# A change to a kernel

A Trainium2 kernel in raw Bass. Each change is traced through the code before it is run; then its result is given, and at the end why.

## The inputs

From the reference program:

~~~python
kernel_name = 'mk_perceiver_d2_seqx_r8_0f4fdb'
~~~

The reference program's inputs, by name, type and shape:

~~~text
x: float32 [1, 64, 128]
ctx_1024: float32 [1, 6272, 128]
mask_Bx1xSxS2_ik1: int32 [1, 1, 64, 6272]
L0_xattn_w_q: float32 [128, 128]
L0_xattn_w_kv: float32 [256, 128]
L0_xattn_w_out: float32 [128, 128]
L0_xattn_b_out: float32 [128]
L0_attn_wq_w: float32 [128, 128]
L0_attn_wq_b: float32 [128]
L0_attn_wk_w: float32 [128, 128]
L0_attn_wk_b: float32 [128]
L0_attn_wv_w: float32 [128, 128]
L0_attn_wv_b: float32 [128]
L0_ffn_gate_w: float32 [8, 128]
L0_ffn_gate_b: float32 [8]
L0_ffn_w1: float32 [8, 512, 128]
L0_ffn_b1: float32 [8, 512]
L0_ffn_w2: float32 [8, 128, 512]
L0_ffn_b2: float32 [8, 128]
L1_xattn_Wq: float32 [128, 128]
L1_xattn_bq: float32 [128]
L1_xattn_Wk: float32 [128, 128]
L1_xattn_bk: float32 [128]
L1_xattn_Wv: float32 [128, 128]
L1_xattn_bv: float32 [128]
L1_xattn_Wo: float32 [128, 128]
L1_xattn_bo: float32 [128]
L1_attn_Wqkv: float32 [128, 384]
L1_attn_bqkv: float32 [384]
L1_attn_Wout: float32 [128, 128]
L1_attn_bout: float32 [128]
L1_ffn_gate_w: float32 [128, 16]
L1_ffn_gate_b: float32 [16]
L1_ffn_ew1: float32 [16, 128, 256]
L1_ffn_ew3: float32 [16, 128, 256]
L1_ffn_ew2: float32 [16, 256, 128]
L1_ffn_sw1: float32 [2, 128, 256]
L1_ffn_sw3: float32 [2, 128, 256]
L1_ffn_sw2: float32 [2, 256, 128]
~~~

## The kernel

This version passes the check below. Parts that the changes do not touch are left out, as marked.

~~~python
from contextlib import ExitStack
import numpy as np
import concourse.bass as bass
from concourse import mybir
F32 = mybir.dt.float32
BF16 = mybir.dt.bfloat16
I32 = mybir.dt.int32
U32 = mybir.dt.uint32
ALU = mybir.AluOpType
ACT = mybir.ActivationFunctionType
AX = mybir.AxisListType
D = 128
L = 64
NH = 16
HD = D // NH
NP = NH // 2
S = 6272
T = 128
CT = 7
C = CT * T
NC = S // C
NT = S // T
HC = C // 2
# ... lines 24 to 26 left out
TERMS = [(0, 0), (1, 0), (0, 1), (1, 1), (0, 2), (2, 0)]
NR = len(TERMS) * 2 * HD
NS = NR + 3
MASKED = -float(2 ** 30)
E0, H0 = 8, 512
K0 = H0 // 128
E1, H1 = 16, 256
K1 = H1 // 128
NSH = 2
NE1 = E1 + NSH
CAP = 10
NOT_ASSIGNED = -1e30
MATS = {}
# ... lines 40 to 45 left out
ROWS = {}
# ... lines 47 to 52 left out
CONS = {}
_at = 0
for _n, _w in (("ident", D), ("head", NH), ("qsel", 6), ("cos2", HD), ("nsin", HD // 2), ("sin", HD // 2), ("iota", E1),
               ("bk1", 1), ("b1", E0 * K0)):
    CONS[_n] = (_at, _at + _w)
    _at += _w
# ... lines 59 to 65 stand in the diff
            return ctx.enter_context(nc.sbuf_tensor(name, shape, dt))
        def sem(name):
            return ctx.enter_context(nc.semaphore(name))
        mats = sb("mats", [128, NMAT])
        rows = sb("rows", [1, NROW])
        cons = sb("cons", [128, NCON])
        mat = {n: mats[:, a:b] for n, (a, b) in MATS.items()}
        row = {n: rows[0:1, a:b] for n, (a, b) in ROWS.items()}
# ... lines 74 to 80 stand in the diff
        shift_pick = sb("shift_pick", [128, 3, NS], BF16)
        w12 = sb("w12", [128, E0 * H0 + E0 * K0 * D])
        w1 = w12[:, 0:E0 * H0].rearrange("p (e h) -> p e h", e=E0)
        w2 = w12[:, E0 * H0:].rearrange("p (e d) -> p e d", d=D)
        w2s = w12[:, 0:NE1 * K1 * D].rearrange("p (e d) -> p e d", d=D)
        x = sb("x", [L, D])
        bn = sb("bn", [L, 6])
        mu_var = sb("mu_var", [L, 2])
        var_eps = sb("var_eps", [L, 1])
        rstd = sb("rstd", [L, 1])
# ... lines 91 to 98 stand in the diff
        qb1 = sb("qb1", [NR, NP * L], BF16)
        qb2 = sb("qb2", [NR, NP * L], BF16)
        qb3 = sb("qb3", [NR, NP * L], BF16)
        scratch = sb("scratch", [128, 3 * NH * L])
        qr1 = scratch[0:NR, 0:NP * L]
        qr2 = scratch[0:NR, NP * L:2 * NP * L]
        q_sb = scratch[0:L, 2 * NP * L:2 * NP * L + NP * NR].rearrange("p (u t r) -> p u t r", u=NP, t=len(TERMS))
# ... lines 106 to 112 left out
        mpart = sb("mpart", [128, 3, NP], BF16)
        mdiag = scratch[:, 0:3 * NP * 64].bitcast(BF16).rearrange("p (k u m) -> p k u m", k=3, u=NP)
        probs = sb("probs", [128, 2, NH * L])
# ... lines 116 to 121 stand in the diff
        mask_max = sb("mask_max", [128, NC])
        row_open = sb("row_open", [L, 2])
        o_sb = sb("o_sb", [128, 4 * L])
        rec = sb("rec", [L, NH])
# ... lines 126 to 135 left out
        lg = sb("lg", [L, E1])
# ... lines 137 to 140 left out
        h0 = probs[:, :, :].rearrange("p a b -> p (a b)").rearrange("p (b e k l) -> p b e k l", b=4, e=2, k=K0)
        sm = sb("sm", [L, 8])
        sc = sb("sc", [L, E1])
        gb1_all = sb("gb1_all", [L, E1])
        wm = sb("wm", [L, E1])
# ... lines 146 to 149 left out
        gT = sb("gT", [E1, L])
# ... lines 151 to 156 left out
        PS = ctx.enter_context(nc.psum_tensor("PS", [128, 8, 512], F32))
        x_in_sem = sem("x_loaded")
        cons_in_sem = sem("cons_loaded")
        first_mats_sem = sem("first_mats_loaded")
        mats_sem = sem("mats_loaded")
        w0_sem = sem("mlp0_loaded")
        w1_sem = sem("mlp1_loaded")
        ctx_in = [sem("ctx_in_even"), sem("ctx_in_odd")]
        ks_in = [sem("kstack_in_even"), sem("kstack_in_odd")]
        raw_in = [sem("mask_raw_in_even"), sem("mask_raw_in_odd")]
        mc_in = [sem("mask_in_even"), sem("mask_in_odd")]
        out_sem = sem("out_stored")
        const_ready = sem("const_ready")
        dve_step = sem("dve_step")
        var_ready, rstd_ready, xn_ready = sem("var_ready"), sem("rstd_ready"), sem("xn_ready")
        xnT_ps, xnT_ready = sem("xnT_ps"), sem("xnT_ready")
        q_ps, q_ready, qrep_ps, qb1_ready, qstack_ready = (sem(n) for n in
            ("q_ps", "q_ready", "qrep_ps", "qb1_ready", "qstack_ready"))
        k_ps, kf_ready, k1_ready, kr_ready, k2_ready, k3_ready = (sem(n) for n in
            ("k_ps", "kf_ready", "k1_ready", "kr_ready", "k2_ready", "k3_ready"))
        a_ps, a_used = sem("a_ps"), sem("a_used")
# ... lines 178 to 184 stand in the diff
            ("qkv_ps", "qk_ready", "qkT_ps", "kbd_ready", "qbd_ready", "srow_ps", "diag_ready", "st_ps", "sp_ready", "sa_pv"))
        g_ps, h_ps, hb_ready, h_ready, y_ps, y_used = (sem(n) for n in
            ("gate_ps", "h_ps", "hb_ready", "h_ready", "y_ps", "y_used"))
        lg_ready, exp_ready, wm_ready, wmT_ps, gT_ready, g1_ps = (sem(n) for n in
            ("lg_ready", "exp_ready", "wm_ready", "wmT_ps", "gT_ready", "gates_ps"))
        m_ps, silu_ready, m_ready, z_ps, z_used = (sem(n) for n in ("m_ps", "silu_ready", "m_ready", "z_ps", "z_used"))
        x_final = sem("x_final")
        ALL, LATER = ((NC + 1) // 2, NC // 2), ((NC - 1) // 2, NC // 2 - 1)
        def ctx_loads(par, ph, half):
            return half + 1 if ph == 0 else ALL[par] + (ph - 1) * LATER[par] + half
# ... lines 195 to 202 stand in the diff
            with eng.Fori(0, (NC - 3) // 2) as i:
                step(2 * i + 1, 1, i)
                step(2 * i + 2, 0, i + 1)
            step(NC - 2, 1, NC // 2 - 1)
            step(NC - 1, 0, NC // 2)
        def over_later_chunks(eng, step):
            with eng.Fori(1, NC // 2) as i:
# ... lines 210 to 217 left out
        def once(eng, value):
            return value if isinstance(value, int) else eng.snap(value)
        block = ctx.enter_context(nc.Block())
        @block.sync
        def _(sp):
            sp.dma_start(x[:, :], x_in).then_inc(x_in_sem, 16)
            sp.dma_start(cons[:, :], cons_in).then_inc(cons_in_sem, 16)
            sp.dma_start(mats[:, 0:2 * D], mats_in[:, 0:2 * D]).then_inc(first_mats_sem, 16)
            def load_ctx(at, par):
                sp.dma_start(ctx_c[:, par, :], ctx_t[:, bass.ds(at, C)]).then_inc(ctx_in[par], 16)
            load_ctx(0, 0)
            load_ctx(C, 1)
            sp.dma_start(mats[:, 2 * D:], mats_in[:, 2 * D:]).then_inc(mats_sem, 16)
            sp.dma_start(rows[:, :], rows_in).then_inc(mats_sem, 16)
            def restack(at, par, parts=(0, 1, 2)):
                for t, (kp, _) in enumerate(TERMS):
                    if kp in parts:
                        sp.dma_start(kstack[2 * HD * t:2 * HD * (t + 1), par, :, :],
                                     kparts[:, kp, bass.ds(at, C)]).then_inc(ks_in[par], 16)
            def load_mask(at, par):
# ... lines 238 to 247 stand in the diff
                    ahead = once(sp, (c + 2) * C)
                    split = once(sp, c + (NC * l + 1))
                    scored = once(sp, NP * c + (NC * NP * l - NP + 1))
                    if not isinstance(c, int) or c + 2 < NC:
                        sp.wait_ge(k_ps, split)
                        load_ctx(ahead, par)
                    if l:
                        if known(c, 0):
                            sp.wait_ge(mask_ready, NC)
# ... lines 257 to 261 left out
                    if known(c, 0):
                        if l:
                            sp.wait_ge(s_ps, NT)
                    else:
                        sp.wait_ge(a_ps, scored)
                    restack(at, par, (0,))
                    settled()
                    sp.wait_ge(k2_ready, split)
                    restack(at, par, (1,))
                    settled()
                    sp.wait_ge(k3_ready, split)
# ... lines 273 to 280 stand in the diff
                    sp.wait_ge(y_ps, 2)
# ... lines 282 to 287 stand in the diff
                    sp.wait_ge(v_ps, tiles)
# ... lines 289 to 299 stand in the diff
            sp.dma_start(w1s, f1w13[:, 0]).then_inc(w1_sem, 16)
            sp.dma_start(w3s, f1w13[:, 1]).then_inc(w1_sem, 16)
            sp.wait_ge(x_final, 1)
# ... lines 303 to 305 left out
        def _(pool):
            def power(n):
                pool.wait_ge(var_ready, n + 1)
                nc.gpsimd.tensor_tensor(out=rstd[:, :], in0=var_eps[:, :], in1=neg_half[:, :],
                                        op=ALU.pow).then_inc(rstd_ready, 1)
            def split_k(l):
                def step(c, par, half):
                    part = [kparts[:, k, bass.ds(c * C, C)] for k in range(3)]
                    pool.wait_ge(k1_ready, NC * l + c + 1)
                    nc.gpsimd.tensor_tensor(out=kr[:, par, :], in0=kf[:, par, :], in1=part[0],
                                            op=ALU.subtract).then_inc(kr_ready, 1)
                    pool.wait_ge(k2_ready, NC * l + c + 1)
                    nc.gpsimd.tensor_tensor(out=part[2], in0=kr[:, par, :], in1=part[1],
                                            op=ALU.subtract).then_inc(k3_ready, 1)
# ... lines 320 to 329 stand in the diff
                power(n)
        @block.scalar
        def _(act):
            def qb1_copy(l):
                act.wait_ge(qrep_ps, l + 1)
                nc.scalar.activation(qb1[:, :], PS[0:NR, 6, :], ACT.Copy).then_inc(qb1_ready, 1)
            def split_k(l):
                def step(c, par, half):
                    act.wait_ge(k_ps, NC * l + c + 1)
                    src = PS[:, 0:2, 0:HC]
                    dst = kf[:, par, :].rearrange("p (h c) -> p h c", h=2)
                    if l:
                        nc.scalar.activation(dst, src, ACT.Identity, bias=con["bk1"]).then_inc(kf_ready, 1)
                    else:
                        nc.scalar.activation(dst, src, ACT.Copy).then_inc(kf_ready, 1)
                    act.wait_ge(kf_ready, NC * l + c + 1)
                    nc.scalar.activation(kparts[:, 0, bass.ds(c * C, C)], kf[:, par, :], ACT.Copy).then_inc(k1_ready, 1)
                    act.wait_ge(kr_ready, NC * l + c + 1)
                    nc.scalar.activation(kparts[:, 1, bass.ds(c * C, C)], kr[:, par, :], ACT.Copy).then_inc(k2_ready, 1)
                return step
            def shift(l):
                act.wait_ge(shift_ps, l + 1)
                nc.scalar.activation(qstack[NR:NS, :, :, :].rearrange("p a b c -> p (a b c)"),
                                     PS[NR:NS, 0:2, :].rearrange("p a b -> p (a b)"),
                                     ACT.Copy).then_inc(shift_ready, 1)
            def exps(l):
                def step(c, par, half):
# ... lines 357 to 366 stand in the diff
                act.wait_ge(st_ps, s + 1)
                nc.scalar.activation(probs[0:L, 0, :], PS[0:L, 0:2, :].rearrange("p a b -> p (a b)"),
                                     ACT.Exp, scale=SCALE).then_inc(sp_ready, 1)
            split_k(0)(0, 0, 0)
            qb1_copy(0)
            over_chunks(act, split_k(0), first=False)
            shift(0)
            exps(0)
# ... lines 375 to 382 stand in the diff
                                     ACT.Relu).then_inc(h_ready, 1)
            qb1_copy(1)
# ... lines 385 to 387 left out
            sa_exp(1)
            act.wait_ge(lg_ready, 1)
            nc.scalar.activation(sc[:, :], lg[:, :], ACT.Exp, bias=sm[:, 0:1], accum_out=sm[:, 1:2]).then_inc(exp_ready, 1)
# ... lines 391 to 397 left out
        def _(dve):
            count = [0]
            def link(ins):
                count[0] += 1
                ins.then_inc(dve_step, 1)
                dve.wait_ge(dve_step, count[0])
            def layernorm(n):
# ... lines 405 to 408 left out
                nc.vector.tensor_scalar(xn[:, :], x[:, :], mu_var[:, 0:1], rstd[:, 0:1], ALU.subtract,
                                        ALU.mult).then_inc(xn_ready, 1)
                dve.wait_ge(xnT_ps, n + 1)
                nc.vector.tensor_copy(xnT[:, :], PS[:, 7, 0:L]).then_inc(xnT_ready, 1)
            def queries(l):
                dve.wait_ge(q_ps, l + 1)
                src = PS[0:L, 7, 0:D].rearrange("p (u r) -> p u r", u=NP)
                nc.vector.tensor_copy(q_sb, src[:, :, None, :].to_broadcast([L, NP, len(TERMS), 2 * HD])).then_inc(q_ready, 1)
# ... lines 417 to 424 left out
                for part, src in ((1, qb2), (2, qb3)):
                    for hh in range(2):
# ... lines 427 to 433 left out
                        ins = nc.vector.scalar_tensor_tensor(out=o, in0=a, scalar=qsel[0:NR, 2 * part + hh:2 * part + hh + 1],
                                                             in1=b, op0=ALU.mult, op1=ALU.add)
                    if part == 1:
                        link(ins)
                    else:
                        ins.then_inc(qstack_ready, 1)
# ... lines 440 to 446 stand in the diff
                        scores = PS[:, 2 + 2 * (u % 2):4 + 2 * (u % 2), 0:HC]
                        if l:
                            dve.wait_ge(a_used, n - 1)
                            nc.vector.tensor_tensor_reduce(
                                out=masked_out[:, u % 2, :].rearrange("p (h c) -> p h c", h=2), in0=scores,
                                in1=mask_c[:, par, :].rearrange("p (h c) -> p h c", h=2), scale=1.0,
                                scalar=run_max[:, 1 - par, u:u + 1], op0=ALU.add, op1=ALU.max,
# ... lines 454 to 461 left out
            def shift_parts(l):
                dve.wait_ge(a_used, NC * NP * (l + 1))
                if l:
                    link(nc.vector.tensor_scalar(negm[:, :], run_max[:, 0, :], -1.0, None, ALU.mult))
                else:
                    link(nc.vector.tensor_reduce(out=negm[:, :], in_=row_max[:, :, :].rearrange("p c u -> p u c"),
                                                 axis=AX.X, op=ALU.max, negate=True))
# ... lines 469 to 471 left out
                link(nc.vector.tensor_tensor(out=mpart[:, 2, :], in0=negm_r1[:, :], in1=mpart[:, 1, :], op=ALU.subtract))
                for part in range(3):
# ... lines 474 to 489 stand in the diff
                        dve.wait_ge(v_ps, NT * l + t + 1)
# ... lines 491 to 502 stand in the diff
                nc.vector.tensor_copy(o_sb[:, :], PS[:, 4, 0:4 * L]).then_inc(osb_ready, 1)
                dve.wait_ge(oT_ps, f + 1)
                base = PS[0:L, 7, 0:1]
                p0 = base.ap[0]
                def view(off, dims):
                    return bass.AP(tensor=base.tensor, offset=base.offset + off, ap=[[p0[0], p0[1]]] + dims)
# ... lines 509 to 514 left out
                nc.vector.tensor_tensor(out=ao[:, 12 * HD:].rearrange("p (j d) -> p j d", d=HD),
                                        in0=view(3 * 128, [[32, 4], [1, HD]]),
                                        in1=rec[:, 12:16, None].to_broadcast([L, 4, HD]), op=ALU.mult).then_inc(ao_ready, 1)
# ... lines 518 to 522 left out
            def self_attention(s):
                dve.wait_ge(qkv_ps, s + 1)
                if s == 0:
                    src = PS[0:L, 0, 0:2 * D].rearrange("p (h d) -> p h d", d=HD)
# ... lines 527 to 543 left out
                nc.vector.tensor_tensor(out=kbd[:, :, :], in0=qkT[:, 1, None, :].to_broadcast(full),
                                        in1=con["head"][:, :, None].to_broadcast(full), op=ALU.mult).then_inc(kbd_ready, 1)
                nc.vector.tensor_tensor(out=qbd[:, :, :], in0=qkT[:, 0, None, :].to_broadcast(full),
                                        in1=con["head"][:, :, None].to_broadcast(full), op=ALU.mult).then_inc(qbd_ready, 1)
                dve.wait_ge(srow_ps, s + 1)
                link(nc.vector.tensor_reduce(out=sa_negm[:, :], in_=PS[0:L, 2:4, :].rearrange("p a (h l) -> p (a h) l", l=L),
                                             axis=AX.X, op=ALU.max, negate=True))
                nc.vector.tensor_tensor(out=sa_diag[:, :, :], in0=sa_negm[:, :, None].to_broadcast([L, NH, L]),
                                        in1=ident[0:L, None, 0:L].to_broadcast([L, NH, L]),
                                        op=ALU.mult).then_inc(diag_ready, 1)
            def mlp0():
                dve.wait_ge(g_ps, 1)
# ... lines 556 to 561 left out
                for b in range(E0 // 2):
                    dve.wait_ge(h_ps, b + 1)
                    for e in range(2):
                        nc.vector.tensor_tensor(
                            out=h0[:, b, e, :, :],
                            in0=PS[:, 1 + b, 256 * e:256 * e + 256].rearrange("p (k l) -> p k l", k=K0),
                            in1=b1[:, 2 * b + e, :, None].to_broadcast([128, K0, L]), op=ALU.add).then_inc(hb_ready, 1)
                for e in range(E0):
                    if e % 4 == 0:
                        dve.wait_ge(y_ps, e // 4 + 1)
                    link(nc.vector.scalar_tensor_tensor(out=x[:, :], in0=PS[0:L, 5 + e // 4, D * (e % 4):D * (e % 4 + 1)],
# ... lines 573 to 580 stand in the diff
                link(nc.vector.scalar_tensor_tensor(out=sc[:, :], in0=sc[:, :], scalar=sm[:, 2:3], in1=gb1_all[:, :],
                                                    op0=ALU.mult, op1=ALU.add))
                link(nc.vector.max(out=top8[:, :], in_=sc[:, :]))
                link(nc.vector.max_index(out=top_i[:, :], in_max=top8[:, :], in_values=sc[:, :]))
                link(nc.vector.tensor_copy(top_f[:, :], top_i[:, :]))
                nc.vector.tensor_scalar(hot[:, 0, :], con["iota"][0:L, :], top_f[:, 0:1], None, ALU.is_equal)
                link(nc.vector.tensor_scalar(hot[:, 1, :], con["iota"][0:L, :], top_f[:, 1:2], None, ALU.is_equal))
# ... lines 588 to 590 left out
                nc.vector.tensor_tensor(out=wm[:, :], in0=wm[:, :], in1=hot[:, 1, :], op=ALU.add).then_inc(wm_ready, 1)
                dve.wait_ge(wmT_ps, 1)
# ... lines 593 to 601 left out
                nc.vector.tensor_tensor(out=gT[:, :], in0=wmT[:, :], in1=cut1[:, :], op=ALU.mult).then_inc(gT_ready, 1)
                dve.wait_ge(g1_ps, 1)
                link(nc.vector.tensor_copy(gates[:, :], PS[0:L, 6, 128:128 + E1]))
                def accumulate(e):
# ... lines 606 to 608 left out
                    ins = nc.vector.scalar_tensor_tensor(out=x[:, :], in0=PS[0:L, 4 + (e // 4) % 2, D * (e % 4):D * (e % 4 + 1)],
                                                         scalar=weight, in1=x[:, :], op0=ALU.mult, op1=ALU.add)
                    if e == E1:
                        ins.then_inc(x_final, 1)
# ... lines 613 to 616 left out
                for b in range(NE1 // 2):
# ... lines 618 to 620 left out
                    nc.vector.tensor_tensor(out=h1[:, b % 2],
                                            in0=PS[:, b % 4, :].rearrange("p (e w k l) -> p e w k l", e=2, w=2, k=K1)[:, :, 1],
                                            in1=act1[:, b % 2], op=ALU.mult).then_inc(m_ready, 1)
                    if b % 2 == 1 and b >= 3:
                        for e in range(2 * (b - 3), 2 * (b - 3) + 4):
                            accumulate(e)
                for e in range(E1 - 4, E1 + 1):
# ... lines 628 to 634 stand in the diff
            link(nc.vector.memset(shift_pick[:, :, :], 0.0))
            for part in range(3):
                nc.vector.memset(shift_pick[:, part, NR + part:NR + part + 1], 1.0)
            nc.vector.memset(run_max[:, :, :], -3.0e38)
            link(nc.vector.memset(vaug[:, :, :, HD:HD + 1], 1.0))
            nc.vector.tensor_copy(valid_ident[:, :], ident[0:L, 0:L]).then_inc(const_ready, 1)
            dve.wait_ge(x_in_sem, 16)
            layernorm(0)
# ... lines 643 to 650 stand in the diff
            finish(0, pv_done, NT)
            add_projected(0)
            layernorm(1)
# ... lines 654 to 656 left out
            link(nc.vector.tensor_tensor(out=x[:, :], in0=x[:, :], in1=ao[:, :], op=ALU.add))
# ... lines 658 to 676 left out
        def _(pe):
            def transposed_norm(n):
                pe.wait_ge(xn_ready, n + 1)
                nc.tensor.transpose(PS[:, 7, 0:L], xn[:, :], ident[0:L, 0:L]).then_inc(xnT_ps, 1)
                pe.wait_ge(xnT_ready, n + 1)
            def with_bias(dst, lhsT, w, bias, signal):
                nc.tensor.matmul(dst, lhsT, w, start=True, stop=False)
                nc.tensor.matmul(dst, ones[0:1, 0:L], bias, start=False, stop=True).then_inc(signal, 1)
            def queries(l):
                if l:
                    with_bias(PS[0:L, 7, 0:D], xnT[:, :], mat["wq1"], row["bq1"], q_ps)
                else:
                    nc.tensor.matmul(PS[0:L, 7, 0:D], xnT[:, :], mat["wq0"], start=True, stop=True).then_inc(q_ps, 1)
                pe.wait_ge(q_ready, l + 1)
                for p in range(NP):
                    ins = nc.tensor.matmul(PS[0:NR, 6, p * L:(p + 1) * L],
                                           q_sb[:, p].rearrange("p t r -> p (t r)"),
                                           valid_ident[:, :], start=True, stop=True)
                ins.then_inc(qrep_ps, 1)
            def project_k(l, c, par, half, piece=0, pieces=1):
                if piece == 0:
                    pe.wait_ge(ctx_in[par], 16 * ctx_loads(par, 2 * l, half))
                    if not known(c, 0) or l:
                        pe.wait_ge(kf_ready, NC * l + c)
                width = C // max(pieces, 2)
                for at in range(C * piece // pieces, C * (piece + 1) // pieces, width):
                    ins = nc.tensor.matmul(PS[:, at // HC, at % HC:at % HC + width], mat[f"wk{l}"],
                                           ctx_c[:, par, at:at + width], start=True, stop=True)
                if piece == pieces - 1:
                    ins.then_inc(k_ps, 1)
            def pass_a(l):
                def step(c, par, half):
                    if known(c, 0):
                        pe.wait_ge(qstack_ready, l + 1)
                    pe.wait_ge(ks_in[par], 16 * len(TERMS) * stack_loads(par, 2 * l, half))
                    for u in range(NP):
                        n = NP * c + u
                        if not isinstance(n, int) or n >= 2:
                            pe.wait_ge(a_used, NC * NP * l + n - 1)
                        for h in range(2):
                            ins = nc.tensor.matmul(PS[:, 2 + 2 * (u % 2) + h, 0:HC],
                                                   qstack[0:NR, u, :, :].rearrange("p a b -> p (a b)"),
                                                   kstack[0:NR, par, u, h * HC:(h + 1) * HC], start=True, stop=True)
                        ins.then_inc(a_ps, 1)
                        if u < PIECES and (not isinstance(c, int) or c + 2 < NC):
# ... lines 722 to 731 stand in the diff
                ins.then_inc(shift_ps, 1)
            def clear_sums():
                nc.tensor.matmul(PS[:, 4, 0:4 * L], zeros[:, 0:128], zeros[:, :], start=True, stop=True)
            def pv(weights, moving, rows_):
                for n, (j, wc, mc, oc) in enumerate(PV):
                    k = wc.stop - wc.start
                    ins = nc.tensor.matmul(PS[32 * j:32 * j + k, 4, oc], weights[:, wc], moving[:, mc],
                                           start=False, stop=True, skip_group_check=True)
                return ins
            def pass_b(l):
                def scores(c, par, half, k):
                    t = c * CT + k
                    b = (par + k) % 2
                    late = not isinstance(t, int) or t >= 2
                    if k == 0:
                        pe.wait_ge(ctx_in[par], 16 * ctx_loads(par, 2 * l + 1, half))
                    if late:
                        pe.wait_ge(v_ready, NT * l + t - 1)
                    nc.tensor.matmul(PS[:, 5 + b, 0:D], ctx_c[:, par, k * T:(k + 1) * T], mat[f"wv{l}"],
# ... lines 751 to 769 stand in the diff
                scores(0, 0, 0, 0)
                def step(c, par, half):
                    for k in range(CT):
                        t = c * CT + k
                        b = (par + k) % 2
                        if k + 1 < CT:
                            scores(c, par, half, k + 1)
                        elif not isinstance(t, int) or t + 1 < NT:
                            scores(c + 1, 1 - par, half + par, 0)
                        pe.wait_ge(v_ready, NT * l + t + 1)
                        pe.wait_ge(p_ready, NT * l + t + 1)
                        pv(vaug[:, b, :, :].rearrange("p h d -> p (h d)"), probs[:, b, :], 128).then_inc(pv_done, 1)
                over_chunks(pe, step)
            def finish(f):
                pe.wait_ge(osb_ready, f + 1)
                for a in range(4):
                    ins = nc.tensor.transpose(PS[0:L, 7, a * 128:(a + 1) * 128], o_sb[:, a * L:(a + 1) * L], ident)
                ins.then_inc(oT_ps, 1)
                pe.wait_ge(ao_ready, f + 1)
            def project_out(n, w, bias):
                nc.tensor.transpose(PS[:, 6, 0:L], ao[:, :], ident[0:L, 0:L]).then_inc(aoT_ps, 1)
                pe.wait_ge(aoT_ready, n + 1)
                with_bias(PS[0:L, 7, 0:D], aoT[:, :], w, bias, proj_ps)
            def self_attention(s):
                with_bias(PS[0:L, 0, 0:3 * D], xnT[:, :], mat[f"wqkv{s}"], row[f"bqkv{s}"], qkv_ps)
                pe.wait_ge(qk_ready, s + 1)
                for a in range(2):
                    ins = nc.tensor.transpose(PS[:, 1, a * L:(a + 1) * L], qk[:, a * D:(a + 1) * D], ident[0:L, 0:L])
                ins.then_inc(qkT_ps, 1)
                pe.wait_ge(kbd_ready, s + 1)
                for h in range(2):
                    ins = nc.tensor.matmul(PS[0:L, 2 + h, :], qkT[:, 0, :],
                                           kbd[:, 8 * h:8 * h + 8, :].rearrange("p a b -> p (a b)"), start=True, stop=True)
                ins.then_inc(srow_ps, 1)
# ... lines 804 to 808 left out
                for h in range(2):
                    ins = nc.tensor.matmul(PS[0:L, h, :], ones[0:L, 0:L],
                                           sa_diag[:, 8 * h:8 * h + 8, :].rearrange("p a b -> p (a b)"), start=False, stop=True)
                ins.then_inc(st_ps, 1)
                clear_sums()
# ... lines 814 to 842 stand in the diff
                        pe.wait_ge(m_ready, b - 3)
                    for e in range(2):
                        for w, ws in enumerate((w1s, w3s)):
                            for k in range(K1):
                                at = 256 * e + 128 * w + k * L
                                ins = nc.tensor.matmul(PS[:, b % 4, at:at + L], ws[:, 2 * b + e, k * 128:(k + 1) * 128],
                                                       xnT[:, :], start=True, stop=True)
                    ins.then_inc(m_ps, 1)
                def down(b):
                    pe.wait_ge(m_ready, b + 1)
                    for e in (2 * b, 2 * b + 1):
                        y = min(e, E1)
                        if e % 4 == 0 and 8 <= e:
                            pe.wait_ge(z_used, e // 4 - 1)
                        for k in range(K1):
                            ins = nc.tensor.matmul(PS[0:L, 4 + (y // 4) % 2, D * (y % 4):D * (y % 4 + 1)],
                                                   h1[:, b % 2, e % 2, k, :], w2s[:, e * K1 + k, :],
                                                   start=(k == 0 and e <= E1), stop=(k == K1 - 1 and e != E1))
# ... lines 861 to 868 stand in the diff
            project_k(0, 0, 0, 0)
            pe.wait_ge(const_ready, 1)
            transposed_norm(0)
            queries(0)
            project_k(0, 1, 1, 0)
            pe.wait_ge(mats_sem, 32)
            nc.tensor.matmul(PS[:, 7, D:2 * D], ones[0:1, :], row["bv1"], start=True, stop=True).then_inc(bv_ps, 1)
            pe.wait_ge(bv_ready, 1)
            pass_a(0)
            shift(0)
            pe.wait_ge(const_ready, 2)
# ... lines 880 to 891 stand in the diff
            queries(1)
            pass_a(1)
# ... lines 894 to 896 left out
            project_out(1, mat["wo1"], row["bo1"])
# ... lines 898 to 903 left out
def constants():
    con = np.zeros((128, CONS["bk1"][0]), np.float32)
    def put(name, a):
        at = CONS[name][0]
# ... lines 908 to 922 left out
def kernel(**inputs):
# ... lines 924 to 933 left out
    rows = np.concatenate([
        a["L0_xattn_b_out"], a["L0_attn_wq_b"], a["L0_attn_wk_b"], a["L0_attn_wv_b"], a["L1_xattn_bq"], a["L1_xattn_bv"],
        a["L1_xattn_bo"], a["L1_attn_bqkv"], a["L1_attn_bout"], a["L0_ffn_gate_b"], a["L1_ffn_gate_b"],
        a["L0_ffn_b2"].reshape(-1)])[None, :]
    cons = np.concatenate([constants(), by_pair(a["L1_xattn_bk"][None, :]).T,
                           a["L0_ffn_b1"].reshape(E0 * K0, 128).T], axis=1)
    arrays = {
# ... lines 941 to 946 stand in the diff
        "f0w1": a["L0_ffn_w1"].transpose(2, 0, 1),
        "f0w2": a["L0_ffn_w2"].reshape(E0, D, K0, 128).transpose(3, 0, 2, 1).reshape(128, E0 * K0, D),
        "f1w13": np.stack([np.concatenate([a["L1_ffn_ew1"], a["L1_ffn_sw1"]]).transpose(1, 0, 2),
                           np.concatenate([a["L1_ffn_ew3"], a["L1_ffn_sw3"]]).transpose(1, 0, 2)], axis=1),
        "f1w2": np.concatenate([a["L1_ffn_ew2"], a["L1_ffn_sw2"]]).reshape(NE1, K1, 128, D)
                .transpose(2, 0, 1, 3).reshape(128, NE1 * K1, D),
# ... lines 953 to 960 left out
~~~

## The check

Each version is built for the chip and then run in the instruction-level simulator with its race detector on. The run must end, and the outputs must be finite and agree with the reference within bounds. A version can fail by a data race, a semaphore race, a deadlock, NaN or inf, wrong values, a read of memory that it has not written, or a refusal by the build. The simulator fills memory that was never written with NaN and refuses most reads of bytes that still belong to an earlier tile.

## Change 1, to the kernel above

~~~diff
--- before.py
+++ after.py
@@ -59,7 +59,7 @@
 NCON = _at
 PV = [(j, slice(27 * j, 27 * j + 27), slice(3 * L * j, 3 * L * (j + 1)), slice(0, 3 * L)) for j in range(4)]
 PV += [(j, slice(108 + 9 * j, 117 + 9 * j), slice((12 + j) * L, (13 + j) * L), slice(3 * L, 4 * L)) for j in range(4)]
-def perceiver(nc, x_in, ctx_t, mask, mats_in, rows_in, cons_in, f0w1, f0w2, f1w13, f1w2, out, last_stage=6):
+def perceiver(nc, x_in, ctx_t, mask, mask_cols, mats_in, rows_in, cons_in, f0w1, f0w2, f1w13, f1w2, out, last_stage=6):
     ctx = ExitStack()
     with ctx:
         def sb(name, shape, dt=F32):
@@ -74,7 +74,6 @@
         con = {n: cons[:, a:b] for n, (a, b) in CONS.items()}
         ident = con["ident"]
         identb = sb("identb", [128, D], BF16)
-        ident8 = sb("ident8", [128, 8, L], BF16)
         ones = sb("ones", [128, D])
         zeros = sb("zeros", [128, 256])
         neg_half = sb("neg_half", [L, 1])
@@ -91,8 +90,9 @@
         xn = sb("xn", [L, D])
         xnT = sb("xnT", [D, L])
         ctx_c = sb("ctx_c", [128, 2, C])
-        kf = sb("kf", [128, 2, C])
-        kr = sb("kr", [128, 2, C])
+        kfr = sb("kfr", [128, 4 * C])
+        kf = kfr[:, 0:2 * C].rearrange("p (b c) -> p b c", b=2)
+        kr = kfr[:, 2 * C:4 * C].rearrange("p (b c) -> p b c", b=2)
         kparts = sb("kparts", [128, 3, S], BF16)
         kstack = sb("kstack", [128, 2, NP, C], BF16)
         valid_ident = sb("valid_ident", [L, L])
@@ -116,6 +116,9 @@
         vaug = sb("vaug", [128, 2, NH, HD + 1])
         bv_all = sb("bv_all", [128, D])
         mask_raw = kr[:, :, :].bitcast(I32)
+        mask_raw_t = kf[:, :, :].bitcast(I32)
+        mask_t = sb("mask_t", [128, NT * L], BF16)
+        open_scores = kfr[:, 0:2 * NH * L].rearrange("p (b n) -> p b n", b=2)
         mask_add = sb("mask_add", [128, S], BF16)
         mask_c = sb("mask_c", [128, 2, C], BF16)
         masked_out = sb("masked_out", [128, 2, C], BF16)
@@ -178,7 +181,7 @@
         mdiag_ready, shift_ps, shift_ready = sem("mdiag_ready"), sem("shift_ps"), sem("shift_ready")
         v_ps, v_ready, s_ps, p_ready, pv_done = (sem(n) for n in ("v_ps", "v_ready", "s_ps", "p_ready", "pv_done"))
         bv_ps, bv_ready = sem("bv_ps"), sem("bv_ready")
-        mask_ready = sem("mask_ready")
+        mask_ready, open_ready = sem("mask_ready"), sem("open_ready")
         osb_ready, oT_ps, ao_ready, aoT_ps, aoT_ready, proj_ps = (sem(n) for n in
             ("osb_ready", "oT_ps", "ao_ready", "aoT_ps", "aoT_ready", "proj_ps"))
         qkv_ps, qk_ready, qkT_ps, kbd_ready, qbd_ready, srow_ps, diag_ready, st_ps, sp_ready, sa_pv = (sem(n) for n in
@@ -195,8 +198,6 @@
         def stack_loads(par, ph, half):
             before = (0, ALL[par], ALL[par] + LATER[par], 2 * ALL[par] + LATER[par])[ph]
             return before + half + (1 if ph % 2 == 0 else 0)
-        def mask_loads(par, ph, half):
-            return half + 1 if ph == 2 else ALL[par] + half
         def over_chunks(eng, step, first=True):
             if first:
                 step(0, 0, 0)
@@ -238,10 +239,11 @@
                 sp.dma_start(mask_c[:, par, :], mask_add[:, bass.ds(at, C)]).then_inc(mc_in[par], 16)
             def settled():
                 sp.wait_ge(cons_in_sem, 16)
-            def load_raw(at, par):
+            def load_raw(at, at_t, par):
                 for half in range(2):
                     sp.dma_start(mask_raw[L * half:L * (half + 1), par, :],
                                  mask[:, bass.ds(at, C)]).then_inc(raw_in[par], 16)
+                sp.dma_start(mask_raw_t[:, par, 0:CT * L], mask_cols[:, bass.ds(at_t, CT * L)]).then_inc(raw_in[par], 16)
             for l in range(2):
                 def chunk_a(c, par, half):
                     at = once(sp, c * C)
@@ -273,8 +275,8 @@
                     restack(at, par, (2,))
                 over_chunks(sp, chunk_a)
                 if l == 0:
-                    load_raw((NC - 1) * C, 0)
-                    load_raw((NC - 2) * C, 1)
+                    load_raw((NC - 1) * C, 0, 0)
+                    load_raw((NC - 2) * C, CT * L, 1)
                     sp.dma_start(w1, f0w1).then_inc(w0_sem, 16)
                     sp.dma_start(w2, f0w2).then_inc(w0_sem, 16)
                 else:
@@ -282,6 +284,7 @@
                     sp.dma_start(w2s, f1w2).then_inc(w1_sem, 16)
                 def chunk_b(c, par, half):
                     at = once(sp, c * -C + (NC - 1) * C)
+                    at_t = once(sp, c * (CT * L))
                     tiles = once(sp, CT * c + (NT * l - CT))
                     converted = once(sp, c - 1)
                     settled()
@@ -289,11 +292,10 @@
                     sp.wait_ge(s_ps, tiles)
                     load_ctx(at, par)
                     restack(at, par)
-                    if l:
-                        load_mask(at, par)
-                    else:
+                    if l == 0:
+                        settled()
                         sp.wait_ge(mask_ready, converted)
-                        load_raw(at, par)
+                        load_raw(at, at_t, par)
                 over_later_chunks(sp, chunk_b)
             for par in range(2):
                 sp.wait_ge(ks_in[par], 16 * len(TERMS) * 2 * (ALL[par] + LATER[par]))
@@ -320,10 +322,14 @@
                 return step
             power(0)
             over_chunks(pool, split_k(0))
+            pool.wait_ge(k3_ready, NC)
+            nc.gpsimd.memset(kstack[NR:NS, :, :, :].rearrange("p a b c -> p (a b c)").bitcast(U32),
+                             0x3F803F80).then_inc(const_ready, 1)
+            pool.wait_ge(const_ready, 2)
             power(1)
             split_k(1)(0, 0, 0)
+            power(2)
             split_k(1)(1, 1, 0)
-            power(2)
             power(3)
             over_later_chunks(pool, split_k(1))
             for n in (4, 5):
@@ -357,10 +363,15 @@
                     for k in range(CT):
                         t = c * CT + k
                         b = (par + k) % 2
-                        act.wait_ge(s_ps, NT * l + t + 1)
+                        if l:
+                            act.wait_ge(open_ready, t + 1)
+                            src = open_scores[:, b]
+                        else:
+                            act.wait_ge(s_ps, t + 1)
+                            src = PS[:, 2 * b:2 * b + 2, :].rearrange("p a b -> p (a b)")
                         if not isinstance(t, int) or t >= 2:
                             act.wait_ge(pv_done, NT * l + t - 1)
-                        nc.scalar.activation(probs[:, b, :], PS[:, 2 * b:2 * b + 2, :].rearrange("p a b -> p (a b)"),
+                        nc.scalar.activation(probs[:, b, :], src,
                                              ACT.Exp, scale=SCALE).then_inc(p_ready, 1)
                 over_chunks(act, step)
             def sa_exp(s):
@@ -375,8 +386,8 @@
             for par in range(2):
                 act.wait_ge(ks_in[par], 16 * len(TERMS) * (ALL[par] + LATER[par]))
             split_k(1)(0, 0, 0)
+            sa_exp(0)
             split_k(1)(1, 1, 0)
-            sa_exp(0)
             for e in range(E0):
                 act.wait_ge(hb_ready, e + 1)
                 nc.scalar.activation(h0[:, e // 2, e % 2, :, :], h0[:, e // 2, e % 2, :, :],
@@ -440,7 +451,7 @@
             def maxima(l):
                 def step(c, par, half):
                     if l:
-                        dve.wait_ge(mc_in[par], 16 * mask_loads(par, 2, half))
+                        dve.wait_ge(mc_in[par], 16 * (half + 1))
                     for u in range(NP):
                         n = NC * NP * l + NP * c + u
                         dve.wait_ge(a_ps, n + 1)
@@ -474,16 +485,10 @@
                     nc.vector.tensor_tensor(out=mdiag[:, part], in0=mpart[:, part, :, None].to_broadcast([128, NP, 128]),
                                             in1=identb[:, None, :].to_broadcast([128, NP, 128]),
                                             op=ALU.mult).then_inc(mdiag_ready, 1)
+            def mask_tile(c, k):
+                return mask_t[:, bass.ds((c * CT + k) * L, L)][:, None, :]
             def values(l):
                 def step(c, par, half):
-                    if l == 0:
-                        at = bass.ds((NC - 1) * C - c * C, C)
-                        dve.wait_ge(raw_in[par], 32 * (half + 1))
-                        nc.vector.tensor_scalar(mask_add[:, at], mask_raw[:, par, :], 0.0, MASKED,
-                                                ALU.is_equal, ALU.mult).then_inc(mask_ready, 1)
-                        dve.wait_ge(mask_ready, c + 1)
-                        nc.vector.tensor_reduce(out=mask_max[:, bass.ds(c, 1)], in_=mask_add[:, at],
-                                                axis=AX.X, op=ALU.max)
                     for k in range(CT):
                         t = c * CT + k
                         b = (par + k) % 2
@@ -491,12 +496,32 @@
                         if not isinstance(t, int) or t >= 2:
                             dve.wait_ge(pv_done, NT * l + t - 1)
                         src = PS[:, 5 + b, 0:D].rearrange("p (h d) -> p h d", h=NH)
+                        t = c * CT + k
                         if l:
                             nc.vector.tensor_tensor(out=vaug[:, b, :, 0:HD], in0=src,
                                                     in1=bv_all[:, :].rearrange("p (h d) -> p h d", h=NH),
                                                     op=ALU.add).then_inc(v_ready, 1)
+                            if t >= 2:
+                                dve.wait_ge(p_ready, NT + t - 1)
+                            dve.wait_ge(s_ps, NT + t + 1)
+                            nc.vector.tensor_tensor(
+                                out=open_scores[:, b].rearrange("p (h l) -> p h l", l=L),
+                                in0=PS[:, 2 * b:2 * b + 2, :].rearrange("p a (h l) -> p (a h) l", l=L),
+                                in1=mask_tile(c, k).to_broadcast([128, NH, L]),
+                                op=ALU.add).then_inc(open_ready, 1)
                         else:
                             nc.vector.tensor_copy(vaug[:, b, :, 0:HD], src).then_inc(v_ready, 1)
+                            if k == 2:
+                                dve.wait_ge(raw_in[par], 48 * (half + 1))
+                                nc.vector.tensor_scalar(mask_add[:, bass.ds((NC - 1) * C - c * C, C)], mask_raw[:, par, :],
+                                                        0.0, MASKED, ALU.is_equal, ALU.mult)
+                                nc.vector.tensor_scalar(mask_t[:, bass.ds(c * CT * L, CT * L)], mask_raw_t[:, par, 0:CT * L],
+                                                        0.0, MASKED, ALU.is_equal, ALU.mult).then_inc(mask_ready, 1)
+                            if k == 4:
+                                dve.wait_ge(mask_ready, c + 1)
+                                nc.vector.tensor_reduce(out=mask_max[:, bass.ds(c, 1)],
+                                                        in_=mask_add[:, bass.ds((NC - 1) * C - c * C, C)],
+                                                        axis=AX.X, op=ALU.max)
                 over_chunks(dve, step)
             def finish(f, done, n):
                 dve.wait_ge(done, n)
@@ -573,8 +598,8 @@
                                                         scalar=hot[:, 0, e:e + 1], in1=x[:, :], op0=ALU.mult, op1=ALU.add))
             def mlp1():
                 dve.wait_ge(g_ps, 2)
-                nc.vector.tensor_copy(gb1_all[:, :], PS[0:L, 0, E1:2 * E1])
-                link(nc.vector.tensor_copy(lg[:, :], PS[0:L, 0, 0:E1]))
+                nc.vector.tensor_copy(gb1_all[:, :], PS[0:L, 6, 256 + E1:256 + 2 * E1])
+                link(nc.vector.tensor_copy(lg[:, :], PS[0:L, 6, 256:256 + E1]))
                 nc.vector.tensor_reduce(out=sm[:, 0:1], in_=lg[:, :], axis=AX.X, op=ALU.max, negate=True).then_inc(lg_ready, 1)
                 dve.wait_ge(exp_ready, 1)
                 link(nc.vector.reciprocal(sm[:, 2:3], sm[:, 1:2]))
@@ -628,7 +653,6 @@
                     accumulate(e)
             dve.wait_ge(cons_in_sem, 16)
             nc.vector.tensor_copy(identb[:, :], ident)
-            nc.vector.tensor_copy(ident8[:, :, :], ident[:, None, 0:L].to_broadcast([128, 8, L]))
             nc.vector.memset(ones[:, :], 1.0)
             nc.vector.memset(zeros[:, :], 0.0)
             nc.vector.memset(neg_half[:, :], -0.5)
@@ -643,8 +667,6 @@
             queries(0)
             dve.wait_ge(bv_ps, 1)
             nc.vector.tensor_copy(bv_all[:, :], PS[:, 7, D:2 * D]).then_inc(bv_ready, 1)
-            nc.vector.memset(kstack[NR:NS, :, :, :].rearrange("p a b c -> p (a b c)").bitcast(U32),
-                             0x3F803F80).then_inc(const_ready, 1)
             maxima(0)
             shift_parts(0)
             values(0)
@@ -722,10 +744,10 @@
                             project_k(l, c + 2, par, half + 1, u, PIECES)
                 over_chunks(pe, step)
             def shift(l):
-                pe.wait_ge(mdiag_ready, 3 * (l + 1))
                 pe.wait_ge(kf_ready, NC * (l + 1))
-                for h in range(2):
-                    for part in range(3):
+                for part in range(3):
+                    pe.wait_ge(mdiag_ready, 3 * l + part + 1)
+                    for h in range(2):
                         ins = nc.tensor.matmul(PS[0:NS, h, :], shift_pick[:, part, :],
                                                mdiag[:, part, 4 * h:4 * h + 4, :].rearrange("p a b -> p (a b)"),
                                                start=(part == 0), stop=(part == 2))
@@ -751,19 +773,17 @@
                                      start=True, stop=True).then_inc(v_ps, 1)
                     if k == 0:
                         pe.wait_ge(ks_in[par], 16 * len(TERMS) * stack_loads(par, 2 * l + 1, half))
+                    if late:
                         if l:
-                            pe.wait_ge(mc_in[par], 16 * mask_loads(par, 3, half))
-                    if late:
-                        pe.wait_ge(p_ready, NT * l + t - 1)
+                            pe.wait_ge(open_ready, t - 1)
+                        else:
+                            pe.wait_ge(p_ready, t - 1)
                     for h in range(2):
-                        if l:
-                            nc.tensor.matmul(PS[:, 2 * b + h, :], mask_c[:, par, k * T:(k + 1) * T],
-                                             ident8[:, :, :].rearrange("p a b -> p (a b)"), start=True, stop=True)
                         for u in range(4 * h, 4 * h + 4):
                             ins = nc.tensor.matmul(PS[:, 2 * b + h, 128 * (u % 4):128 * (u % 4 + 1)],
                                                    kstack[0:NS, par, u, k * T:(k + 1) * T],
                                                    qstack[0:NS, u, :, :].rearrange("p a b -> p (a b)"),
-                                                   start=not l, stop=True, skip_group_check=True)
+                                                   start=True, stop=True)
                     ins.then_inc(s_ps, 1)
                 clear_sums()
                 pe.wait_ge(shift_ready, l + 1)
@@ -814,29 +834,32 @@
                 pe.wait_ge(sp_ready, s + 1)
                 pv(vaug[0:L, 0, :, :].rearrange("p h d -> p (h d)"), probs[0:L, 0, :], L).then_inc(sa_pv, 1)
             def mlp0():
+                pe.wait_ge(kf_ready, NC + 2)
                 with_bias(PS[0:L, 0, 0:E0], xnT[:, :], mat["gate0"], row["gb0"], g_ps)
                 pe.wait_ge(w0_sem, 32)
-                for e in range(E0):
-                    for k in range(K0):
-                        ins = nc.tensor.matmul(PS[:, 1 + e // 2, 256 * (e % 2) + k * L:256 * (e % 2) + (k + 1) * L],
-                                               w1[:, e, k * 128:(k + 1) * 128], xnT[:, :], start=True, stop=True)
-                    if e % 2:
-                        ins.then_inc(h_ps, 1)
-                for e in range(E0):
-                    pe.wait_ge(h_ready, e + 1)
-                    dst = PS[0:L, 5 + e // 4, D * (e % 4):D * (e % 4 + 1)]
-                    for k in range(K0):
-                        nc.tensor.matmul(dst, h0[:, e // 2, e % 2, k, :], w2[:, e * K0 + k, :], start=(k == 0), stop=False)
-                    ins = nc.tensor.matmul(dst, ones[0:1, 0:L], row["b2"][:, e * D:(e + 1) * D], start=False, stop=True)
-                    if e % 4 == 3:
+                def up(b):
+                    for e in (2 * b, 2 * b + 1):
+                        for k in range(K0):
+                            ins = nc.tensor.matmul(PS[:, 1 + b, 256 * (e % 2) + k * L:256 * (e % 2) + (k + 1) * L],
+                                                   w1[:, e, k * 128:(k + 1) * 128], xnT[:, :], start=True, stop=True)
+                    ins.then_inc(h_ps, 1)
+                def down(b):
+                    for e in (2 * b, 2 * b + 1):
+                        pe.wait_ge(h_ready, e + 1)
+                        dst = PS[0:L, 5 + e // 4, D * (e % 4):D * (e % 4 + 1)]
+                        for k in range(K0):
+                            nc.tensor.matmul(dst, h0[:, b, e % 2, k, :], w2[:, e * K0 + k, :], start=(k == 0), stop=False)
+                        ins = nc.tensor.matmul(dst, ones[0:1, 0:L], row["b2"][:, e * D:(e + 1) * D], start=False, stop=True)
+                    if b % 2 == 1:
                         ins.then_inc(y_ps, 1)
+                up(0)
+                for b in range(E0 // 2):
+                    if b + 1 < E0 // 2:
+                        up(b + 1)
+                    down(b)
             def mlp1():
-                nc.tensor.matmul(PS[0:L, 0, E1:2 * E1], ones[0:1, 0:L], row["gb1"], start=True, stop=True)
-                nc.tensor.matmul(PS[0:L, 0, 0:E1], xnT[:, :], mat["gate1"], start=True, stop=True).then_inc(g_ps, 1)
-                pe.wait_ge(wm_ready, 1)
-                nc.tensor.transpose(PS[0:E1, 6, 0:L], wm[:, :], ident[0:L, 0:L]).then_inc(wmT_ps, 1)
-                pe.wait_ge(gT_ready, 1)
-                nc.tensor.transpose(PS[0:L, 6, 128:128 + E1], gT[:, :], ident[0:E1, 0:E1]).then_inc(g1_ps, 1)
+                nc.tensor.matmul(PS[0:L, 6, 256 + E1:256 + 2 * E1], ones[0:1, 0:L], row["gb1"], start=True, stop=True)
+                nc.tensor.matmul(PS[0:L, 6, 256:256 + E1], xnT[:, :], mat["gate1"], start=True, stop=True).then_inc(g_ps, 1)
                 pe.wait_ge(w1_sem, 48)
                 def up(b):
                     if b >= 4:
@@ -861,8 +884,13 @@
                         if e % 4 == 3 or e == NE1 - 1:
                             ins.then_inc(z_ps, 1)
                 up(0)
+                pe.wait_ge(wm_ready, 1)
+                nc.tensor.transpose(PS[0:E1, 6, 0:L], wm[:, :], ident[0:L, 0:L]).then_inc(wmT_ps, 1)
+                up(1)
+                pe.wait_ge(gT_ready, 1)
+                nc.tensor.transpose(PS[0:L, 6, 128:128 + E1], gT[:, :], ident[0:E1, 0:E1]).then_inc(g1_ps, 1)
                 for b in range(NE1 // 2):
-                    if b + 1 < NE1 // 2:
+                    if 2 <= b + 1 < NE1 // 2:
                         up(b + 1)
                     down(b)
             pe.wait_ge(first_mats_sem, 16)
@@ -880,12 +908,12 @@
             pass_b(0)
             project_k(1, 0, 0, 0)
             finish(0)
-            project_k(1, 1, 1, 0)
             project_out(0, mat["wo0"], row["bo0"])
             transposed_norm(1)
-            pe.wait_ge(kf_ready, NC + 2)
+            pe.wait_ge(kf_ready, NC + 1)
             self_attention(0)
             finish(1)
+            project_k(1, 1, 1, 0)
             transposed_norm(2)
             mlp0()
             transposed_norm(3)
@@ -941,6 +969,7 @@
         "x_in": a["x"][0],
         "ctx_t": a["ctx_1024"][0].T,
         "mask_in": a["mask_Bx1xSxS2_ik1"][0, 0],
+        "mask_cols": a["mask_Bx1xSxS2_ik1"][0, 0].T.reshape(NC, CT, T, L)[::-1].transpose(2, 0, 1, 3).reshape(T, NT * L),
         "mats_in": mats,
         "rows_in": rows,
         "cons_in": cons,
~~~

### Trace

1. Hunks in order.
- Signature: adds `mask_cols`.
- `ident8` (1024 B per partition) goes.
- `kf`, `kr` become views of `kfr` [128, 3584]: kf is columns 0..1791, kr 1792..3583.
- New: `mask_raw_t` on kf, `mask_t` (49*64*2 = 6272 B), `open_scores` on kfr columns 0..2047.
- Semaphore `open_ready`; `mask_loads` dropped.
- SP: `load_raw` makes three DMAs; no `load_mask` in phase B.
- Pool: memset of kstack rows 96..98; power(2) moves before split_k(1)(1).
- ACT: layer 1 exps read `open_scores`; `sa_exp(0)` moves before split_k(1)(1).
- DVE: maxima's `mc_in` count; `values` converts masks at k==2, reduces at k==4 and adds the mask in layer 1; gate logits move to bank 6.
- PE: shift loop order, scores without the mask matmul, mlp0 and mlp1 interleaved, project_k(1,1) later, the kf_ready wait NC+1.
- Host: `mask_cols`.

2. Space: growth is 6272 - 1024 = 5248 B per partition. NMAT, NROW and some buffers are in left-out lines, so no exact total can be formed. The visible large ones (kparts 37632, w12 32768, kstack 28672, kfr 14336, mask_add 12544, scratch 12288 and the rest) come to about 200 KB against about 208 KiB. No overflow is shown.

3. Does `mask_raw_t` land on live kf? The first load follows chunk_a(6), which waits `sp.wait_ge(k3_ready, split)` at split = 7. Pool's k3 follows k2_ready, which ACT raises after reading kr, and Pool had waited k1_ready, the ACT read of kf. Pool's own kf read ended with kr_ready. Both halves are free.

4. Reload for chunk c in parity par: SP waits mask_ready >= c-1. At c=2 that is 1, so chunk 0's conversion is done. The earlier op reading mask_raw carries no increment, but the op behind it on DVE does, and VectorE is strict FIFO. Raw counts: 3 DMAs of 16 make 48, and DVE waits 48*(half+1): chunk 0 at 48, chunk 2 at 96, chunk 6 (half 3) at 192 = 4 loads. It agrees.

5. Can layer 1's kf write overtake the mask read? ACT waits k_ps 8 from `project_k(1, 0, 0, 0)`, after PE waited v_ready 49. The last v_ready follows k==2 of chunk 6 on DVE, and the k==4 `dve.wait_ge(mask_ready, c + 1)` puts completion before it. Ordered.

6. Host layout: `.T.reshape(7, 7, 128, 64)[::-1].transpose(2, 0, 1, 3)` puts source chunk 6-c at position c. Phase B loads context at (6-c)*C for c, and mask_tile takes (7c+k)*64. First tile: chunk 6, k=0, columns 0..63; last: chunk 0, k=6, columns 3072..3135. Correct. -2^30 is exact in BF16.

7. Pool memset: the range is 7168 words on three partitions from 96, and restack DMAs write rows 0..95 only. 0x3F803F80 is 8323199 * 2^7, exact even through fp32. const_ready: can Pool's increment meet PE's wait for 1? Pool first needs k3_ready 7, which needs project_k calls that PE issues after its own wait for 1. So DVE's increment comes first; PE's wait for 2 stands before pass_b(0).

8. Reordered layer boundary. PE: project_k(1,0), finish(0), project_out, norm(1), kf_ready 8, self-attention, finish(1), project_k(1,1), norm(2), mlp0. Pool: power(1), split 0, power(2), split 1, power(3). ACT: split 0 waits kr_ready 8, available once power(1) has var_ready 2, which needs no ACT work; then sa_exp(0). Pool's power(2) needs the finished self-attention, which ACT has served. ACT's split 1 waits k_ps 9, which PE gives after finish(1) without needing Pool. No cycle. Banks 0,1: ACT has read st before sp_ready, which PE awaited before pv; mlp0 waits kf_ready 9 before writing bank 0 and then bank 1.

9. shift: part outer, h inner, each h its own bank; mdiag waits are 1,2,3 then 4,5,6. start only at part 0. Closed by the per-part wait.

10. Layer 1 scores. PE tile t writes banks 2b, 2b+1 after `open_ready` t-1, so tile t-2 is read. Tile 0: shift_ready covers banks 0,1. Tile 1: banks 2,3 were read in maxima, before mdiag. Tile 48 waits 47. With start=True on every 128-column slice, only bits are cleared, each slice being complete in one matmul.

11. DVE tile t: v_ps, pv_done 49+t-1, vaug, p_ready 49+t-1 (ACT has read tile t-2 of the same b), s_ps 49+t+1, open_scores. PE order is scores(t), pv(t-1), scores(t+1). scores(t) needs only opens up to t-2; pv(t-1) needs p of t-1. No cycle at t=0,1,20,48. Operands: one PSUM input, one SBUF BF16 input, SBUF F32 output, all legal; [128,16,64] shapes agree.

12. `open_scores` over kf/kr: columns 0..2047 also take 256 columns of kr. Last reads are the k3 of chunk 6; k3_ready, SP restack, ks_in, PE, a_ps, then DVE maxima stand before values(1). Closed.

13. `if t >= 2:` in `values` sees a loop expression in the middle trips; the other tests use `not isinstance(t, int) or`. Static trips give t=0,1 no wait and t>=2 a wait. For Fori trips a comparison object counted true emits the needed wait. A comparison that raises would stop the build. The printed code does not say which; this stays an unresolved builder question, not a shown fault.

14. Fully masked rows: s plus a shift of 2^30, then -2^30 is added; the same sum in another order, with masked entries of open rows still exp to 0.

15. mask_c: phase A loads only now, so `16 * (half + 1)` matches. SP reads mask_add after mask_ready 7, which follows its writer.

16. mlp0: up(b) uses bank 1+b, down uses 5 and 6; y_ps rises at b=1 and b=3, giving SP's 2. DVE's adds wait only h_ps, so up/down interleaving runs. mlp1: logits and gate bias in bank 6 columns 256..287 are read before wm_ready; the transposes come later. up(0), up(1) use banks 0,1 with no wait; `2 <= b + 1` skips up(1) in the loop, and up(2)..up(8) follow once each. DVE needs no m_ps before gates.

17. Weighing: no race, miscount or cycle was found. The riskiest new access is DVE's write of open_scores over ACT's read, closed by `dve.wait_ge(p_ready, NT + t - 1)`. What remains is the bare `t >= 2` and the untotalled space, both build matters. The expected result is a pass.

Verdict before the run: it passes the check (chance of passing: 75 in 100).

### Result

The version passed the check.

## Why change 1 passed

A near version failed with a data race:

~~~text
RaceCondition: Serialization hazard (Pool instruction with Q7 core 6 writing SBUF partitions 96-111 then Pool instruction with Q7 core 0 writing SBUF partitions 96-111): the earlier instruction is Pool instruction #20 and engine Pool is only synchronized with Pool instructions through #19 when the current instruction issues; two Q7 cores both reading, or both writing, the same 16 SBUF partitions at the same time can corrupt data and hang the Pool engine (seen on trn2 hardware). Make the Pool engine wait for the earlier instruction's completion before it issues the current one.
Earlier instruction:
[cut]
~~~

From that version to this one:

~~~diff
--- before.py
+++ after.py
@@ -323,6 +323,8 @@
             power(0)
             over_chunks(pool, split_k(0))
+            pool.wait_ge(k3_ready, NC)
             nc.gpsimd.memset(kstack[NR:NS, :, :, :].rearrange("p a b c -> p (a b c)").bitcast(U32),
                              0x3F803F80).then_inc(const_ready, 1)
+            pool.wait_ge(const_ready, 2)
             power(1)
             split_k(1)(0, 0, 0)
~~~

The place most likely to break is the new Pool memset between `split_k(0)` and `power(1)`. Its output `kstack[NR:NS, ...]` starts at partition 96, since NR = 96. Q7 cores are counted from the operand's start partition (a settled fact), so core 0 writes it. The subtracts in `split_k` cover 128 partitions from 0, so core 6 writes 96-111 there.

The near version's message names exactly this pair of cores on "SBUF partitions 96-111". The earlier instruction is likely the last k3 subtract of `split_k(0)` and the later one the memset; the listing is cut. The buffers differ (`kparts` and `kstack`), so byte overlap is not needed. The rule comes from the message; the GPSIMD page adds that consecutive Pool instructions are no barrier between cores.

`pool.wait_ge(k3_ready, NC)` holds the memset until k3_ready is 7, when the last subtract is complete. `pool.wait_ge(const_ready, 2)` completes the memset before `split_k(1)(0, 0, 0)` puts core 6 on those partitions again. `power(1)` covers only partitions 0-63. The near version lacks both waits; a version with only one is not run. The simulator pass does not settle the chip.

The trace in hindsight. The outcome was right, but step 7 examined the memset only for bytes, value and const_ready counts, and never its Pool neighbours, so the deciding hazard was missed. Step 17 then named `open_scores` the riskiest access; the near run points to the memset.

Recounted and correct: 48*(half+1) reaching 192, 7168 words, 256 kr columns, mask_t at 7c+k. The pass settles step 13's `t >= 2` (it builds, with no race reported) and step 2's space. Step 2's "about 200 KB" was partly a guess: the six buffers it lists total 138240 B. Step 16's DVE order leaned on left-out lines.

To carry over. When a Pool instruction with a non-zero start partition is put among Pool instructions starting at 0, map Q7 cores to partitions for each and look for a Pool wait on completion on both sides, even when the buffers differ.
